# A change to a kernel

A Trainium2 kernel in raw Bass. Each change is traced through the code before it is run; then its result is given, and at the end why.

## The inputs

The reference program's inputs, by name, type and shape:

~~~text
x: float32 [6250, 256]
src: int32 [100000]
dst: int32 [100000]
L0_gnn_W0: float32 [256, 256]
L0_gnn_b0: float32 [256]
L0_gnn_g0: float32 [256]
L0_gnn_beta0: float32 [256]
L0_gnn_W1: float32 [256, 256]
L0_gnn_b1: float32 [256]
L0_gnn_g1: float32 [256]
L0_gnn_beta1: float32 [256]
L0_mix_w_qkv: float32 [768, 256, 5]
L0_mix_bn_gamma: float32 [768]
L0_mix_bn_beta: float32 [768]
L0_mix_w_dw: float32 [768, 1, 5]
L0_mix_w_pw: float32 [768, 32, 1]
L0_mix_w_res: float32 [256, 512, 1]
L0_mix_b_res: float32 [256]
L0_ffn_W_fx: float32 [256, 512]
L0_ffn_b_fx: float32 [512]
L0_ffn_W_x: float32 [256, 512]
L0_ffn_b_x: float32 [512]
L0_ffn_W_slice: float32 [64, 64]
L0_ffn_b_slice: float32 [64]
L0_ffn_W_q: float32 [64, 64]
L0_ffn_W_k: float32 [64, 64]
L0_ffn_W_v: float32 [64, 64]
L0_ffn_W_out: float32 [512, 256]
L0_ffn_b_out: float32 [256]
L0_ffn_temperature: float32 [1, 8, 1, 1]
~~~

## The kernel

This version passes the check below. Parts that the changes do not touch are left out, as marked.

~~~python
import concourse.bass as bass
from concourse import mybir
from contextlib import ExitStack
F32 = mybir.dt.float32
BF16 = mybir.dt.bfloat16
I32 = mybir.dt.int32
U16 = mybir.dt.uint16
ALU = mybir.AluOpType
ACT = mybir.ActivationFunctionType
AX = mybir.AxisListType
N, D = 6250, 256
P = 128
PT, NT = 125, 50
E = 100000
EQ = E // PT
NCK = 8
PADKEY = 480.0
GRP = 8
NGA = 784
NGRP = NGA // GRP
QS = 4
QS_LOG = 2
NSL = 992
NQ = NSL // QS
SUM_BANKS = ((3, 4, 5, 7), (6, 7))
QUADS_A_TILE = 5
SUMMED = 34
EQ_RING = 4
NSG = NSL // GRP
NPK = 3
# ... lines 31 to 36 stand in the diff
AHEAD = 2
XR = 4
SLOTS = 2 * (NM - 1) + 13
CH3 = 3 * D
NG = 16
H, HD, G = 8, 64, 64
HG = H * G
LN_EPS = 1e-5
MAXN = 0.9999899864196777
ATANH_MAXN = 6.102372169494629
PARTS = (slice(0, 112), slice(112, PT))
def rows_dma(eng, dst, src, sem):
    for p in PARTS:
        eng.dma_start(dst[p], src[p]).then_inc(sem, 16)
GRAM_TILES = dict(zip([(level, back) for level in range(8, 14) for back in range(2)],
                      ((0, 1), (1, 6), (6, 8), (8, 13), (13, 16), (16, 21), (21, 25), (25, 30), (30, 35), (35, 40), (40, 45), (45, 50))))
HIN = 6
# ... lines 54 to 58 left out
Y_TILES = dict(zip(Y_ENDS, zip([Y_FIRST] + list(Y_ENDS.values()), Y_ENDS.values())))
# ... lines 60 to 68 left out
assert sum(GROUPS) == NT
STAGES = ("W", "N", "M", "L", "D", "C", "Q", "V", "X", "Z", "R", "S", "B", "H", "T", "U", "O")
AFTER = {"O": "W", "T": "U", "H": "T", "B": "H", "X": "Z", "D": "C", "L": "D", "M": "L", "N": "M", "W": "N", "R": "S", "Q": "V"}
PE_COST = {"O": 1.2, "W": 1.6, "L": 2.1, "D": 0.6, "H": 1.6, "T": 0.6}
DVE_COST = {"N": 1.6, "M": 1.4, "X": 1.9, "Z": 1.0, "S": 1.3, "V": 1.3, "B": 0.45, "U": 0.5, "R": 0.2, "Q": 0.4}
# ... lines 74 to 80 left out
LATE_TICKS = {"U": (184, 191, 194, 199, 204, 209, 214, 219, 224, 229, 234, 239, 244, 247),
# ... lines 82 to 94 left out
              "N": (216, 220, 221, 225, 230, 232, 237, 241, 245, 245, 247, 249, 250, 253),
              "W": (220, 221, 224, 227, 231, 234, 239, 242, 247, 247, 248, 250, 251, 254),
              "O": (226, 227, 231, 232, 240)}
def second_layer_plan():
    starts = [sum(GROUPS[:g]) for g in range(len(GROUPS))]
    group_of = [g for g, n in enumerate(GROUPS) for _ in range(n)]
    at, nxt, plan = {}, {st: 0 for st in STAGES}, []
# ... lines 102 to 106 left out
    while nxt["O"] < NT:
# ... lines 108 to 110 left out
        for st in STAGES + tuple(CLOSE_STAGES if close else ""):
            while nxt[st] < counts[st]:
# ... lines 113 to 121 left out
                if any(at.get(one, tick + 1) > latest for one in need):
                    break
                if st in room and k >= room[st][0] and at.get((room[st][1], k - room[st][0]), tick) >= tick:
# ... lines 125 to 127 left out
                if st not in "SRVQ" and k and tick - at[st, k - 1] < (EVEN_PACE if tick < EVEN_UNTIL else 1):
# ... lines 129 to 132 left out
                at[st, k] = tick
# ... lines 134 to 154 left out
    for tick, items in late.items():
        left = sorted(items, key=lambda item: (first_tile(item), ORDER_IN_TICK.index(item[0])))
        while left:
            item = next(item for item in left if not any(one in left for one in needed(*item)))
            left.remove(item)
            plan[tick].append(item)
    return plan[:max(late) + 3], at, starts
PLAN, AT, GROUP_START = second_layer_plan()
FLAT = [item for items in PLAN for item in items]
LOGITS_AHEAD = {k: sum(st == "L" for st, _ in FLAT[:FLAT.index(("O", k))]) for k in range(TURNS_FROM)}
TURNS_AHEAD = {k: sum(st == "O" for st, _ in FLAT[:FLAT.index(("L", k))]) for k in range(NT)}
BANK_READS = {item: n + 1 for n, item in enumerate([i for i in FLAT if i[0] in "THD"])}
FIRST_GROUPS = [10, 10, 10, 10, 5, 3, 1, 1]
FIRST_START = [sum(FIRST_GROUPS[:g]) for g in range(len(FIRST_GROUPS))]
ROOTS = {item: n + 1 + 1 + len(FIRST_GROUPS) for n, item in enumerate([i for i in FLAT if i[0] in "SV"])}
def moved_at(tick):
    before = lambda n, lo, hi: PLAN[tick - n] if lo <= tick - n < min(hi, len(PLAN)) else []
# ... lines 172 to 178 left out
Z_FROM, Z_EACH = 112, 5
def scaled_halves():
    at, half = [], Z_FROM
    for g, n in enumerate(FIRST_GROUPS):
        half = max(half, VAR_HALF[g] + 2)
        for _ in range(n):
            if at[-Z_EACH:] == [half] * Z_EACH:
                half += 1
            at.append(half)
    return at
# ... lines 189 to 191 left out
GROUP_OF = [g for g, n in enumerate(GROUPS) for _ in range(n)]
def group_tiles(g):
    return slice(GROUP_START[g], GROUP_START[g] + GROUPS[g])
class Order:
    def __init__(self, eng, sem):
        self.eng, self.sem, self.count = eng, sem, 0
    def link(self, ins):
        ins.then_inc(self.sem, 1)
        self.count += 1
        self.eng.wait_ge(self.sem, self.count)
# ... lines 202 to 210 left out
    def turn(self):
        self.eng.sem_clear(self.sem)
# ... lines 213 to 224 left out
def at_slot(i, k):
    t, odd = divmod(i - k, 2)
# ... lines 227 to 229 left out
def window(step, slot):
    for half in range(max(HALVES, SLOTS)):
        if half < HALVES:
            step(half)
        if half < SLOTS:
            slot(half)
def live(i, lag, n=NT):
    if isinstance(i, int):
        return i - lag if 0 <= i - lag < n else None
    return i - lag
def gps_kernel(nc, a, out):
    ctx = ExitStack()
    with ctx:
        def sb(name, shape, dt=F32):
            return ctx.enter_context(nc.sbuf_tensor(name, shape, dt))
        def sem(name):
            return ctx.enter_context(nc.semaphore(name))
        x_d = a["x"].rearrange("(p t) c -> p t c", t=NT)
        x2_d = nc.dram_tensor("x2_rows", (N, D), F32, kind="Internal").ap().rearrange("(p t) c -> p t c", t=NT)
        out_d = out.rearrange("(p t) c -> p t c", t=NT)
# ... lines 250 to 255 stand in the diff
        nodes = nodes_all[0:PT, :].rearrange("p (t c) -> p t c", c=D)
        big = whole[:, NT * 257:]
        ffw = whole[0:PT, 0:2 * NT * 257].rearrange("p (h t c) -> p t h c", h=2, c=257)[:, :, :, 0:D]
        turned = whole[:, 0:2 * NT * 257].rearrange("p (h t c) -> p t h c", h=2, c=257)[:, :, :, 0:2 * PT]
# ... lines 260 to 267 stand in the diff
        arena_b = sb("arena_b", [P, 16 * 257 + 2 * GRP * PT])
        def carve(arena, at, shape, dt=F32, parts=P):
            n = 1
            for s in shape:
                n *= s
            words = n if dt in (F32, I32) else (n + 1) // 2
            v = arena[0:parts, at:at + words]
            if dt != F32:
                v = v.bitcast(dt)
            if len(shape) == 2:
                v = v.rearrange("p (a b) -> p a b", b=shape[1])
            elif len(shape) == 3:
                v = v.rearrange("p (a b c) -> p a b c", b=shape[1], c=shape[2])
            return v, at + words
        keys, o = carve(arena_a, 0, [2, NCK * P])
        e_src, o = carve(arena_a, o, [EQ], I32, PT)
        code, o = carve(arena_a, o, [EQ], I32, PT)
        reach, _ = carve(arena_a, o - EQ, [NGRP], I32, NT)
        reach_f, _ = carve(arena_a, o - EQ + NGRP, [NGRP], F32, NT)
        idle_f, _ = carve(arena_a, o - EQ + 2 * NGRP, [NGRP], F32, NT)
        bins, o = carve(arena_a, 4750 - 7 * (NT + 1), [7, NT + 1])
        assert o <= 4750
        s_dst, o = carve(arena_a, 0, [NGA], I32)
        s_row, o = carve(arena_a, o, [NSL])
        assert o <= 2 * NCK * P - 2 * (NQ // PACK)
        slot_row, o = carve(arena_a, 2 * NCK * P, [NSL], I32, 1)
        need_row, o = carve(arena_a, o, [2, NQ], U16, 1)
        tile_row, o = carve(arena_a, o, [NQ], F32, 1)
        pack_row, _ = carve(arena_a, 2 * NCK * P - 2 * (NQ // PACK), [NQ // PACK], I32, 1)
        free_row, o = carve(arena_a, o, [2, NGRP], U16, 1)
        assert o <= 4750 - 7 * (NT + 1)
        free_end = o
        away, _ = carve(arena_b, 0, [GRP, PT])
        tcmp, _ = carve(arena_b, 0, [NSL], F32, NT)
        place, _ = carve(arena_b, NSL, [NSL])
        pick, _ = carve(arena_b, 2 * NSL, [NPK, NSL])
        bin_f, _ = carve(arena_b, 2 * NSL, [EQ], F32, PT)
        counted, o = carve(arena_b, 2 * NSL + EQ, [EQ], F32, PT)
        bin_b, o = carve(arena_b, o, [EQ], BF16, PT)
        ident_b, o = carve(arena_b, o, [PT + 1], BF16, PT)
        ident_b = ident_b[:, 0:PT]
        sizes, o = carve(arena_b, o, [3, NT])
        assert o <= 5 * NSL
        eq_ring = [carve(arena_b, 2 * NSL + EQ + k * EQ // 2, [EQ], BF16, PT)[0] for k in range(2)]
        eq_ring += [carve(arena_a, NCK * P + k * EQ // 2, [EQ], BF16, PT)[0] for k in range(2)]
        wstage, _ = carve(arena_b, 5 * NSL, [2, 2, D])
        split_f, o = carve(arena_b, 5 * NSL, [(NCK - 1) * P])
        shift_col, o = carve(arena_b, o, [P], F32, NT)
        minus_p, o = carve(arena_b, o, [P], F32, NT)
        assert o <= 16 * 257 + 2 * GRP * PT
        split_i = keys.bitcast(I32)
        gam, o = carve(arena_b, 16 * 257 + 2 * GRP * PT - 2 * D, [D], F32, PT)
# ... lines 320 to 328 left out
        bins_i = sb("bins_i", [P, 2, NT + 1], I32)
        tile_cols = sb("tile_cols", [NT, 6])
        pair_end, last_step, first_less, tile_quads, idle_before = (tile_cols[:, k:k + 1] for k in (0, 2, 3, 4, 5))
        lane = sb("lane", [P, 1], I32)
        block_id = sb("block_id", [P, NCK], I32)
        sign = sb("sign", [P, 7])
        sign_b = sb("sign_b", [P, 3, NCK])
        flip = sb("flip", [P, 6])
        flip_b = sb("flip_b", [P, 4, NCK])
# ... lines 338 to 343 left out
        split, wa = carve(big, 0, [4, CH3], F32, 3)
        split_bf, wa = carve(big, wa, [3, CH3], BF16, 3)
        wqkv, wa = carve(big, wa, [2, CH3])
        wqkv_flat = big[:, wa - 2 * CH3:wa]
        wblock, wa = carve(big, wa, [6, P])
        wblock_flat = big[:, wa - 6 * P:wa]
        wres, wa = carve(big, wa, [4, D])
        wres_flat = big[:, wa - 4 * D:wa]
        bres, wa = carve(big, wa, [D], F32, PT)
        qbias3, wa = carve(big, wa, [CH3], BF16, 3)
        wres_stage, wa = carve(big, wa, [2, 2 * D])
        bn_gam, wa = carve(big, wa, [CH3])
        bn_bet, wa = carve(big, wa, [CH3])
        pw_stage, wa = carve(big, wa, [6, 32])
        pw_turned, wa = carve(big, wa, [6, 32])
        dw_stage, wa = carve(big, wa, [6, 5])
        assert wa <= NT * 257
        hin, _ = carve(big, NT * 257, [HIN, 257], F32, PT)
        y_ring, wa = carve(big, NT * 257 + HIN * 257, [Y_PARTS * Y_PART, D], F32, PT)
        yT_ring, wa = carve(big, wa, [4, PT])
        assert wa <= NT * 257 + 6 * 5 * D
        wq_stage, wa = carve(big, NT * 257, [6, 5 * D])
        prod, wa = carve(big, wa, [4, CH3])
        chunk_row, _ = carve(big, wa, [NSL], F32, 1)
        cov, wa = carve(big, wa, [2, D])
        mu, wa = carve(big, wa, [D])
        muT, wa = carve(big, wa, [2])
        offT, wa = carve(big, wa, [2])
        off_row, wa = carve(big, wa, [D], F32, 1)
        assert wa <= NT * 257 + NT * D
        e_tmp, wa = carve(big, NT * 257 + 6 * 5 * D, [2, EQ], I32, PT)
        less, _ = carve(big, wa, [NT, NT], BF16)
        upper, wa = carve(big, NT * 257 + 6 * 5 * D + 4 * CH3 + 2 * D + D + 4 + D, [NCK * P // 2])
        assert wa <= NT * 257 + NT * D
# ... lines 378 to 383 left out
        junk, o = carve(nodes_all, o, [2 * CH3], F32, PT)
        hin_w, o = carve(nodes_all, o, [2, D], F32, PT)
        ft, o = carve(nodes_all, o, [2, D], F32, PT)
        assert o <= NT * D
        wqkv_w, o = carve(arena_b, 2 * D + 4 * PT, [2, CH3])
        wqkv_w_flat = arena_b[:, o - 2 * CH3:o]
        wblock_w, o = carve(arena_b, o, [6, P])
        wblock_w_flat = arena_b[:, o - 6 * P:o]
        wres_w, o = carve(arena_b, o, [4, D])
        wres_w_flat = arena_b[:, o - 4 * D:o]
        bres_w, o = carve(arena_b, o, [D], F32, PT)
        qbias_w, o = carve(arena_b, o, [CH3], BF16, 3)
        b0_row, o = carve(arena_b, o, [D], F32, PT)
        assert o <= 16 * 257 + 2 * GRP * PT - 2 * D
        away_b, o = carve(arena_b, 0, [GRP, PT], BF16)
        u_two, o = carve(arena_b, o, [2, D], F32, PT)
# ... lines 400 to 413 stand in the diff
        wxT, o = carve(nodes_all, o, [4, D])
        lsplit, o = carve(nodes_all, o, [4, HG], F32, 3)
        lsplit_bf, o = carve(nodes_all, o, [3, HG], BF16, 3)
        lbrow, o = carve(nodes_all, o, [HG], F32, 3)
        bo_row, o = carve(nodes_all, o, [D], F32, 3)
        gb_row, o = carve(nodes_all, o, [D], F32, 3)
        turned_cols, o = carve(nodes_all, o, [P], F32, NT)
        assert o <= NT * D
        w_fx, o = carve(arena_a, 0, [2, HG])
        w_out, o = carve(arena_a, o, [H, D], F32, HD)
        b_fx, o = carve(arena_a, o, [HG], F32, 1)
        beta_row, o = carve(arena_a, o, [HG], F32, 1)
        assert o <= 4750
        m_out, _ = carve(arena_b, 16 * 257 + 2 * GRP * PT - 4 * D, [4, D])
        x2_all = mixo
        tok, o = carve(arena_b, 0, [4, 257])
# ... lines 430 to 437 left out
        assert o <= 16 * 257 + 2 * GRP * PT - 4 * D
# ... lines 439 to 447 left out
        few = sb("few", [PT, NT], I32)
# ... lines 449 to 452 left out
        order_row = sb("order_row", [1, NT], I32)
        ps = ctx.enter_context(nc.psum_tensor("ps", [P, 8, 512], F32))
        sems = {}
        def s(name):
            if name not in sems:
                sems[name] = sem(name)
            return sems[name]
        sort_buf = {}
        at = 1 + sum(range(1, 8))
        for level in range(8, 18):
            sort_buf[level] = ((at + 1) % 2, (at + 1 + level - 7) % 2)
            at += 1 + (level - 7) + 7
        def run_halves(v, width, gap):
            g = v[:, 0:width].rearrange("p (g c) -> p g c", c=2 * gap)
            return g[:, :, 0:gap], g[:, :, gap:2 * gap]
        def tile_numbers(engine):
            held = {}
            def tile_of(k):
                part = k // 16
                if part not in held:
                    held.clear()
                    _, held[part] = nc.values_load_multi_w_load_instructions(
                        order_row[0:1, part * 16:min(part * 16 + 16, NT)], [engine], min_val=0, max_val=NT - 1,
# ... lines 476 to 481 stand in the diff
        def first_rows_stored(engine):
            for g in range(NT // 10):
                engine.wait_ge(s(f"x1_stored{g}"), 160)
        def all_mix_stored(engine):
            engine.wait_ge(s("mix_tiles_done"), 1)
            for par in range(2):
                engine.wait_ge(s(f"mix_stored{par}"), 16 * parity_count(NM - 1 - (NM - 1 - par) % 2))
        block = ctx.enter_context(nc.Block())
        @block.sync
        def _(sp):
            sp.dma_start(e_src, a["src"].rearrange("(p c) -> p c", c=EQ)).then_inc(s("edges_loaded"), 16)
            sp.dma_start(code, a["dst"].rearrange("(p c) -> p c", c=EQ)).then_inc(s("edges_loaded"), 16)
            for k in range(5):
                rows_dma(sp, nodes[:, 10 * k:10 * k + 10, :], x_d[:, 10 * k:10 * k + 10, :], s(f"nodes_back{k}"))
            for l in range(2):
                sp.dma_start(wstage[:, l, :, :], a[f"L0_gnn_W{l}"].rearrange("(b p) d -> p b d", p=P)).then_inc(s("gw_loaded"), 16)
            sp.dma_start(wq_stage, a["L0_mix_w_qkv"].rearrange("(j p) c k -> p j (c k)", p=P)).then_inc(s("wq_loaded"), 16)
            mix = lambda name: a[f"L0_mix_{name}"]
            ffn = lambda name: a[f"L0_ffn_{name}"]
            for dst, src in ((wres_stage, mix("w_res").rearrange("(b p) c k -> p b (c k)", p=P)),
# ... lines 502 to 506 left out
                sp.dma_start(dst, src).then_inc(s("small_loaded"), 16)
            for dst, src in ((w_small[0:HD, 0, :], ffn("W_slice")),
                             (w_small[HD:P, 0, :], ffn("W_slice")),
                             (w_small[0:HD, 1, :], ffn("W_q")),
                             (w_small[0:HD, 2, :], ffn("W_k")),
                             (w_small[0:HD, 3, :], ffn("W_v")),
                             (b_x8[:, :], ffn("b_x").rearrange("(h c) -> h c", c=HD)),
                             (b_sl[:, :], ffn("b_slice").partition_broadcast(3)),
                             (inv_temp[:, :], ffn("temperature").rearrange("a h b c -> (a h b c)").partition_broadcast(P))):
                sp.dma_start(dst, src).then_inc(s("ffn_loaded"), 16)
            def store_xn(k):
                sp.wait_ge(s("xn_ready"), 10 * (k + 1))
                rows_dma(sp, xn_d[:, 10 * k:10 * k + 10, :], nodes[:, 10 * k:10 * k + 10, :], s("xn_stored"))
            def store_y(k):
                sp.wait_ge(s("xw_kept"), Y_PART * (k + 1))
                rows_dma(sp, table_d[0][:, Y_PART * k:Y_PART * (k + 1), :],
                         y_ring[:, Y_PART * (k % Y_PARTS):Y_PART * (k % Y_PARTS + 1), :], s(f"y_stored{k % Y_PARTS}"))
# ... lines 524 to 535 stand in the diff
                sp.dma_start(dst, a[src].partition_broadcast(PT)).then_inc(s("gamma_loaded"), 16)
            def free_slots(l, first):
                _, quads_before = nc.values_load_multi_w_load_instructions(
                    free_row[0:1, l, first:first + 16], [mybir.EngineType.SP], min_val=1, max_val=2 * NQ,
                    skip_runtime_bounds_check_because="a sum of clamped counts, held to one or more by a maximum before it is stored")
                return quads_before
            for first in range(0, NGRP - RG, 16):
                quads_before = free_slots(0, first)
                for grp in range(first, min(first + 16, NGRP - RG)):
# ... lines 545 to 550 stand in the diff
            all_mix_stored(sp)
            sp.wait_ge(s("z_ready"), NT)
            sp.dma_start(gam, a["L0_gnn_g1"].partition_broadcast(PT)).then_inc(s("gamma_loaded"), 16)
            sp.dma_start(bet, a["L0_gnn_beta1"].partition_broadcast(PT)).then_inc(s("gamma_loaded"), 16)
            sp.dma_start(wx_stage, ffn("W_x").rearrange("(k p) n -> p k n", p=P)).then_inc(s("first_ffn_loaded"), 16)
# ... lines 556 to 561 stand in the diff
                for grp in range(first, min(first + 16, NGRP - RG)):
# ... lines 563 to 568 stand in the diff
            for dst, src in ((w_fx, ffn("W_fx").rearrange("(k p) n -> p k n", p=P)),
                             (w_out, ffn("W_out").rearrange("(h c) n -> c h n", c=HD)),
                             (b_fx, ffn("b_fx").rearrange("(o n) -> o n", o=1))):
                sp.dma_start(dst, src).then_inc(s("ffn_loaded"), 16)
            for par in range(2):
                sp.wait_ge(s(f"x2_stored{par}"), 16 * (NT // 2))
            for k in range(5):
                rows_dma(sp, x2_all[:, 10 * k:10 * k + 10, :], x2_d[:, 10 * k:10 * k + 10, :], s(f"nodes_back{k}"))
            tile_of = tile_numbers(mybir.EngineType.SP)
            for k in range(NT):
                tile = tile_of(k)
                sp.wait_ge(s("out_ready"), k + 1)
                for p in PARTS:
                    sp.dma_start(out_d[p, tile, :], x2_all[p, k, :].unsqueeze(1)).then_inc(s("out_stored"), 16)
            sp.wait_ge(s("out_stored"), 32 * NT)
            sp.wait_ge(s("xn_stored"), 160)
            y_all_stored(sp)
            first_rows_stored(sp)
        @block.gpsimd
        def _(pool):
# ... lines 589 to 594 left out
            po.link(pool.memset(ident[:, :], 0.0))
            po.link(pool.affine_select(out=ident[:, :], in_=ident[:, :], compare_op=ALU.not_equal, fill=1.0, base=0,
                                       pattern=[[-1, P]], channel_multiplier=1))
            po.link(pool.iota(iota_row[:, :], [[1, PT]], **iota))
            po.link(pool.iota(tcmp, [[1, NSL]], **iota))
            po.link(pool.memset(minus_p, -float(P)))
            po.link(pool.memset(counts[:, 0:1], 0.0))
            po.link(pool.iota(lane[:, :], [[0, 1]], base=0, channel_multiplier=1))
            po.link(pool.iota(block_id[:, :], [[1, NCK]], base=0, channel_multiplier=0))
            po.link(pool.iota(place[:, 0:(NSL // P) * P], [[0, NSL // P], [1, P]], base=0, channel_multiplier=-1, allow_small_or_imprecise_dtypes=True))
            po.link(pool.iota(place[:, (NSL // P) * P:NSL], [[1, NSL % P]], base=0, channel_multiplier=-1, allow_small_or_imprecise_dtypes=True))
            pool.sem_inc(s("consts_set"), 1)
            pool.wait_ge(s("prods_ready"), 1)
            po.link(pool.iota(chunk_row, [[1, NSL]], base=1, channel_multiplier=0, allow_small_or_imprecise_dtypes=True))
            pool.sem_inc(s("consts_set"), 1)
            def gather_group(l, grp):
# ... lines 611 to 617 stand in the diff
                        bass.IndirectOffsetOnAxis(ap=s_dst[:, n:n + 1], axis=0)).then_inc(s(f"gathered{slot}"), 16)
            for l in range(2):
                if l == 0:
                    pool.wait_ge(s("dst_ready"), 1)
                    pool.wait_ge(s("ring_free"), 1)
                    y_all_stored(pool)
                else:
                    pool.wait_ge(s("ring_free"), 2)
                    first_rows_stored(pool)
                for grp in range(NGRP):
                    gather_group(l, grp)
        @block.scalar
        def _(act):
            ao = Order(act, s("act_order"))
            act.wait_ge(s("bins_ready"), 1)
            act.wait_ge(s("consts_set"), 1)
# ... lines 634 to 652 left out
            def normalize(first, stop):
                for t in range(first, stop):
# ... lines 655 to 667 left out
            def keep_tiles(level, back):
                if (level, back) in Y_TILES:
                    first, stop = Y_TILES[level, back]
                    turned, made = y_banks(level, back)
                    for t in range(first, stop + 1):
                        if t < stop:
                            keep_turned(t, turned)
                        if t > first:
# ... lines 676 to 686 left out
            for level in range(8, 18):
                gap = 1 << (level - 8)
                blocks = NCK - 1 if level <= 14 else NCK
# ... lines 690 to 710 left out
                if level == 13:
                    act.wait_ge(s("stats_made"), STATS["gram"])
                    act.activation(offT.unsqueeze(2), ps[:, 6:8, D:257], ACT.Copy, scale=1.0 / N).then_inc(s("off_ready"), 1)
                    act.activation(cov, ps[:, 6:8, 0:D], ACT.Copy, scale=1.0 / N).then_inc(s("cov_ready"), 1)
# ... lines 715 to 720 left out
            act.activation(split_f, split_i[:, 1, 0:(NCK - 1) * P], ACT.Copy).then_inc(s("halves_ready"), 1)
# ... lines 722 to 726 left out
            for l in range(2):
                def first_half(grp):
                    for k in range(GRP // 2):
                        act.activation(away_b[:, k, :], iota_row[:, :], ACT.Abs, bias=s_row[:, grp * GRP + k:grp * GRP + k + 1])
                def onehots(grp, rest=False, l=l):
                    made = (grp - RG + 1) * (GRP // QS) + NQ * l
# ... lines 733 to 735 left out
                    for k in range(GRP // 2 if rest else 0, GRP):
                        ins = act.activation(far[:, k, :], iota_row[:, :], ACT.Abs, bias=s_row[:, grp * GRP + k:grp * GRP + k + 1])
                    ao.link(ins)
                    ao.link(act.activation(onehot[:, GRP * (grp % RG):GRP * (grp % RG + 1), :], far, ACT.Relu, scale=-1.0, bias=ones[:, 0:1]))
# ... lines 740 to 810 left out
                act.wait_ge(s("rows_ready"), 2)
                act.wait_ge(s("ring_free"), l + 1)
                if l == 0:
                    y_all_stored(act)
                    act.wait_ge(s("xn_stored"), 160)
                y_tile, store_tile = tile_numbers(mybir.EngineType.Activation), tile_numbers(mybir.EngineType.Activation)
# ... lines 817 to 854 left out
                x1_tile, base_tile = tile_numbers(mybir.EngineType.Activation), tile_numbers(mybir.EngineType.Activation)
# ... lines 856 to 877 left out
                def second_step(st, k):
# ... lines 879 to 891 left out
                    if st == "Z":
# ... lines 893 to 895 left out
                        act.activation(th_ring[:, k % 2, :], acc[:, k, 0:D], ACT.Tanh).then_inc(s("tanh_done"), 1)
# ... lines 897 to 902 left out
                    if st == "D":
# ... lines 904 to 906 left out
                        act.activation(xlT_ring, ps[:, 5, 0:2 * PT].rearrange("p (k c) -> p k c", k=2), ACT.Copy).then_inc(s("bank5_read"), 1)
# ... lines 908 to 913 left out
                if l == 0:
                    load_rows(0)
                    load_rows(1)
                    for grp in range(AHEAD):
                        onehots(grp)
# ... lines 919 to 928 left out
                else:
                    factor_root()
                    for grp in range(AHEAD):
                        onehots(grp)
                    first_rows_stored(act)
# ... lines 934 to 947 left out
                    assert all(st not in "UX" for items in PLAN[-2:] for st, k in items)
# ... lines 949 to 980 left out
        def _(pe):
# ... lines 982 to 1006 left out
            for n in range(12):
                k, j = divmod(n, 6)
# ... lines 1009 to 1012 left out
            for n in range(8):
                k, b = divmod(n, 2)
# ... lines 1015 to 1020 left out
            def keep_busy(bank, n, width=4 * P):
                for _ in range(n):
# ... lines 1023 to 1037 left out
            def y_tiles(first, stop, turned, made):
                for t in range(first, stop + 1):
                    if t < stop:
                        turn_tile(t, turned)
                    if t > first:
# ... lines 1043 to 1091 left out
            for level in range(8, 18):
                blocks = NCK - 1 if level <= 14 else NCK
# ... lines 1094 to 1111 left out
                if level == 17:
                    blocks = NCK - 1
                    pe.matmul(ps[0:1, 3, 3 * P:3 * P + NGRP], ones[0:NT, 0:1], reach_f, start=True, stop=True)
# ... lines 1115 to 1146 left out
            pe.wait_ge(s("halves_ready"), 1)
            for j in range((NSL + P - 1) // P):
                ns = slice(j * P, min(j * P + P, NSL))
                at = ps[:, 4 + j // 4, j % 4 * P:j % 4 * P + ns.stop - ns.start]
                back = [k for k in range(NPK) if 0 <= j - k < NCK - 1]
                pe.matmul(at, minus_p, tcmp[:, ns], start=True, stop=False)
                for k in back:
                    mm = pe.matmul(at, split_f[:, (j - k) * P:(j - k + 1) * P], pick[:, k, ns], start=False, stop=(k == back[-1]))
            mm.then_inc(s("pairs_made"), 1)
            pe.wait_ge(s("weights_moved"), 5)
            pe.wait_ge(s("rows_ready"), 2)
            for l in range(2):
                pe.wait_ge(s("agg_added_credit"), l + 1)
                loaded = {}
                def products(half):
                    for q in (2 * half, 2 * half + 1):
# ... lines 1163 to 1170 stand in the diff
                    loaded["slots"], loaded["needs"] = slots, needs
                def quad_of(at, l=l):
                    r, k = divmod(at, ROUND // QS)
                    if k == 0:
                        load_numbers(r)
                    slots, needs = loaded["slots"], loaded["needs"]
                    q, banks, width = at + NQ * l, SUM_BANKS[l], 257 - l
                    if k * QS % GRP == 0:
                        pe.wait_ge(s("onehot_ready"), 2 * r + k * QS // GRP + 1 + NSG * l)
                    pe.wait_ge(s("landed"), needs[k])
                    if at >= len(banks):
                        pe.wait_ge(s("agg_added"), q - len(banks) + 1)
                    for n in range(QS):
                        mm = pe.matmul(ps[0:PT, banks[at % len(banks)], 0:width], onehot[:, ROUND * (r % 2) + QS * k + n, :],
                                       gat[:, bass.ds(slots[QS * k + n], 1), 0:width].squeeze(), start=(n == 0), stop=(n == QS - 1))
# ... lines 1186 to 1252 left out
                def set_up(tick):
# ... lines 1254 to 1265 left out
                    if tick == 2:
                        pe.wait_ge(s("first_ffn_loaded"), 48)
                        for n in range(8):
                            j, k = divmod(n, 2)
# ... lines 1270 to 1281 left out
                def second_step(st, k):
# ... lines 1283 to 1303 left out
                    if st == "L":
# ... lines 1305 to 1310 left out
                        for n in range(2):
                            mm = pe.matmul(ps[0:PT, 4, :], xlT_ring[:, n, :], wc[:, n, :], start=False, stop=(n == 1))
# ... lines 1313 to 1399 left out
        def _(dve):
            do = Order(dve, s("dve_order"))
            link = do.link
            bit_i = bins_i[:, 0, 0:NCK]
            dve.wait_ge(s("consts_set"), 1)
            for j in range(7):
                link(dve.tensor_scalar(bins_i[:, 1, j:j + 1], lane[:, :], j, 1, ALU.arith_shift_right, ALU.bitwise_and))
            link(dve.tensor_scalar(sign[:, :], bins_i[:, 1, 0:7], 2.0, -1.0, ALU.mult, ALU.add))
            link(dve.tensor_tensor(flip[:, :], sign[:, 0:6], sign[:, 1:7], ALU.mult))
            for j in range(3):
                link(dve.tensor_scalar(bit_i, block_id[:, :], j, 1, ALU.arith_shift_right, ALU.bitwise_and))
# ... lines 1411 to 1417 left out
            link(dve.scalar_tensor_tensor(out=bin_f, in0=quot, scalar=-float(NT), in1=e_src, op0=ALU.mult, op1=ALU.add))
# ... lines 1419 to 1422 left out
            for t in range(SUMMED, NT):
                link(dve.tensor_scalar(eq_ring[2 + t % 2], bin_b, float(t), 0.0, ALU.is_lt, ALU.add, accum_out=counts[0:PT, t:t + 1]))
            do.mark(dve.memset(counts[0:PT, NT:NT + 1], float(EQ)))
            do.wait()
            dve.sem_inc(s("counts_ready"), 1)
            def take_ranks():
# ... lines 1429 to 1443 left out
                for t in range(NT):
                    if t >= EQ_RING:
                        dve.wait_ge(s("eq_used"), t - EQ_RING + 1)
                    dve.tensor_scalar(eq_ring[t % EQ_RING], bin_b, float(t), rank[0:PT, t:t + 1], ALU.is_equal, ALU.mult).then_inc(s("eq_made"), 1)
                    if t == EQ_RING:
# ... lines 1449 to 1452 left out
                        link(dve.tensor_scalar(perm[:, :], iota_row[0:NT, 0:NT], rank_cols[:, 1:2], None, ALU.is_equal))
# ... lines 1454 to 1458 left out
                link(dve.tensor_tensor(keys.bitcast(I32)[0:PT, 0, 0:EQ], bin_i, code, ALU.bitwise_or))
# ... lines 1460 to 1506 left out
            dve.tensor_scalar(c0, c2, float(D), 1e-30, ALU.mult, ALU.max).then_inc(s("norm2_ready"), 1)
# ... lines 1508 to 1532 left out
            width = (NCK - 1) * P
# ... lines 1534 to 1603 left out
            for level in range(8, 18):
                blocks = NCK - 1 if level <= 14 else NCK
# ... lines 1606 to 1615 left out
                assert cur == sort_buf[level][0]
# ... lines 1617 to 1629 left out
                assert cur == sort_buf[level][1]
                dve.sem_inc(s("columns_merged"), 1)
                if level == 15:
# ... lines 1633 to 1637 left out
                    do.mark(dve.tensor_scalar(ceil_i, quads_to, float(P - 1), None, ALU.add))
# ... lines 1639 to 1646 left out
                    do.mark(dve.tensor_scalar(ceil_i[:, T], quads[:, T], float(QS - 1), None, ALU.add))
                    do.mark(dve.tensor_tensor(held[:, 0:NT], floor_i[:, 0:NT], quads[:, T], ALU.add))
                    do.mark(dve.memset(held[:, NT:NT + 1], float(NGA)))
                    do.mark(dve.tensor_scalar(first7[:, T], floor_i[:, 0:NT], -float(GRP - 1), None, ALU.add))
# ... lines 1651 to 1655 left out
                    do.mark(dve.tensor_scalar(idle[:, T], bin_id[:, T], float(QUADS_A_TILE), None, ALU.mult))
                    do.mark(dve.memset(quads_to[:, NT:NT + 1], float(NQ)))
                    do.mark(dve.tensor_scalar(held, held, 1.0, None, ALU.max))
                    do.wait()
                    link(dve.tensor_tensor_scan(quads_to[:, NT - 1:0:-1], moved[:, NT:1:-1], idle[:, NT - 1:0:-1], float(NQ), ALU.add, ALU.min))
# ... lines 1661 to 1664 left out
                    link(dve.tensor_scalar(quads_to, quads_to, float(QS), None, ALU.mult))
# ... lines 1666 to 1669 left out
                if level == 16:
# ... lines 1671 to 1673 left out
                    link(dve.tensor_scalar(reach, iota_row[0:NT, 0:NGRP], float(GRP), first_less, ALU.mult, ALU.subtract))
# ... lines 1675 to 1696 left out
            link(dve.tensor_scalar(s_dst, keys.bitcast(I32)[:, 1, 0:NGA], 8191, None, ALU.bitwise_and))
            dve.sem_inc(s("dst_ready"), 1)
            y_all_stored(dve)
            link(dve.memset(gat[:, :, D:257], 1.0))
            dve.engine_nop().then_inc(s("ring_free"), 1)
            dve.wait_ge(s("tiles_made"), 1)
            halved = lambda ap: ap.rearrange("p (k c) -> p k c", k=2)
            do.mark(dve.tensor_scalar(tile_row, ps[0:1, 5, 0:NQ], float(NT - 1), None, ALU.min))
            do.mark(dve.tensor_tensor(halved(pick[:, 0, :]), ps[:, 6:8, 0:NSL // 2], halved(place), ALU.is_equal))
            dve.wait_ge(s("columns_turned"), 20)
            width = (NCK - 1) * P
            turned = ps[:, 2:4, :].rearrange("p a b -> p (a b)").bitcast(I32)[:, 0:width]
            dve.tensor_scalar(split_i[:, 1, 0:width], turned, 13, 8191, ALU.arith_shift_right, ALU.bitwise_and).then_inc(s("halves_split"), 1)
            for k in range(1, NPK):
                do.mark(dve.scalar_tensor_tensor(out=halved(pick[:, k, :]), in0=ps[:, 6:8, 0:NSL // 2], scalar=-float(k * P), in1=halved(place),
                                                 op0=ALU.add, op1=ALU.is_equal))
            do.wait()
            dve.sem_inc(s("picks_made"), 1)
            dve.wait_ge(s("tiles_made"), 2)
            dve.wait_ge(s("consts_set"), 2)
            link(dve.scalar_tensor_tensor(out=halved(chunk_row), in0=ps[0:1, 6:8, 0:NSL // 2], scalar=-1.0, in1=halved(chunk_row), op0=ALU.mult, op1=ALU.add))
            link(dve.scalar_tensor_tensor(out=halved(chunk_row), in0=ps[0:1, 0:2, 0:NSL // 2], scalar=bins[0:1, 5, 0:1], in1=halved(chunk_row), op0=ALU.add, op1=ALU.min))
            in_word = lambda ap, k: ap.rearrange("p (w c) -> p w c", c=PACK)[:, :, k]
            for k in (2, 1, 0):
                link(dve.scalar_tensor_tensor(out=in_word(tile_row, k), in0=in_word(tile_row, k + 1), scalar=64.0, in1=in_word(tile_row, k),
                                              op0=ALU.mult, op1=ALU.add))
            do.mark(dve.tensor_scalar(slot_row, chunk_row, -1.0, None, ALU.add))
            last_of_quad = chunk_row.rearrange("p (q c) -> p q c", c=QS)[:, :, QS - 1]
            for l in range(2):
# ... lines 1726 to 1732 stand in the diff
            link(dve.memset(acc[:, 32:NT, :], 0.0))
            dve.wait_ge(s("pairs_made"), 1)
            dve.wait_ge(s("halves_ready"), 1)
            link(dve.tensor_scalar(s_row, ps[:, 4:6, :].rearrange("p a b -> p (a b)")[:, 0:NSL], -1.0, None, ALU.mult))
            dve.sem_inc(s("rows_ready"), 1)
            def clear_rows(g):
                dve.wait_ge(s(f"x1_stored{g}"), 160)
                link(dve.memset(acc[:, 10 * g:10 * g + 10, :], 0.0))
            for l in range(2):
                if l == 0:
                    link(dve.memset(acc[:, 0:16, :], 0.0))
                    dve.wait_ge(s("weights_moved"), 5)
                    link(dve.memset(acc[:, 16:32, :], 0.0))
                else:
                    dve.engine_nop().then_inc(s("ring_free"), 1)
                    all_mix_stored(dve)
# ... lines 1749 to 1754 left out
                def addition(at, l=l):
                    if at % (16 * PACK) == 0:
                        _, loaded = nc.values_load_multi_w_load_instructions(
                            pack_row[0:1, at // PACK:min(at // PACK + 16, NQ // PACK)], [mybir.EngineType.DVE], min_val=0, max_val=64 ** PACK - 1,
                            skip_runtime_bounds_check_because="four tile numbers of six bits, each held to NT - 1 by a minimum")
                        words[:] = loaded
                    q, banks, width = at + NQ * l, SUM_BANKS[l], 257 - l
                    word = words[at // PACK % 16]
                    to = acc[:, bass.ds(((word >> (6 * (at % PACK))) & 63).with_bounds(min_val=0, max_val=NT - 1), 1), 0:width]
# ... lines 1764 to 1766 left out
                    dve.tensor_tensor(to, ps[0:PT, banks[at % len(banks)], 0:width].unsqueeze(1), to, ALU.add).then_inc(s("agg_added"), 1)
# ... lines 1768 to 1830 left out
                def add_bias(k):
                    if k == 0:
                        dve.wait_ge(s("gamma_loaded"), 48)
                    row = x1_ring[:, k % X1_RING, :]
                    dve.wait_ge(s(f"x1_row{k % X1_RING}"), 16 * (k // X1_RING + 1))
                    do.mark(dve.tensor_tensor(row, row, b0_row, ALU.add))
# ... lines 1837 to 1904 left out
                def second_step(st, k, tick):
                    row = acc[:, k, 0:D]
                    if st == "U":
# ... lines 1908 to 1911 left out
                        dve.scalar_tensor_tensor(out=u_two[:, k % 2, :], in0=row, scalar=rdeg[:, k:k + 1], in1=x1_ring[:, k % X1_RING, :],
                                                 op0=ALU.mult, op1=ALU.add).then_inc(s("u_ready"), 1)
                    if st == "B":
                        dve.wait_ge(s("bank5_read"), BANK_READS["H", k])
                        do.mark(dve.bn_stats(lnst[:, k, :], row))
# ... lines 1917 to 1929 left out
                    if st == "Z":
                        link(dve.scalar_tensor_tensor(out=row, in0=row, scalar=mean[:, k:k + 1], in1=gam, op0=ALU.subtract, op1=ALU.mult))
                        dve.scalar_tensor_tensor(out=row, in0=row, scalar=cols[:, 2, k:k + 1], in1=bet, op0=ALU.mult, op1=ALU.add).then_inc(s("z_ready"), 1)
                    if st == "X":
# ... lines 1934 to 1938 left out
                        do.mark(dve.scalar_tensor_tensor(out=row, in0=th_ring[:, k % 2, :], scalar=1.0, in1=row, op0=ALU.add, op1=ALU.mult))
                        do.wait()
                        dve.tensor_tensor(row, row, base, ALU.add).then_inc(s("x2_made"), 1)
                        dve.wait_ge(s("x2_made"), k + 1)
                        do.mark(dve.bn_stats(lnst[:, k, :], row))
# ... lines 1944 to 1952 left out
                    if st == "N":
# ... lines 1954 to 1997 left out
def kernel(**inputs):
# ... lines 1999 to 2004 left out
    for name, value in inputs.items():
        value = _np.ascontiguousarray(value)
        arrays[f"in_{name}_dram"] = value
        args[name] = nc.dram_tensor(f"in_{name}_dram", value.shape, _mybir.dt.from_np(value.dtype), kind="ExternalInput").ap()
    out = nc.dram_tensor("out_0_dram", (N, D), _mybir.dt.float32, kind="ExternalOutput").ap()
# ... lines 2010 to 2012 left out
~~~

## The check

Each version is built for the chip and then run in the instruction-level simulator with its race detector on. The run must end, and the outputs must be finite and agree with the reference within bounds. A version can fail by a data race, a semaphore race, a deadlock, NaN or inf, wrong values, a read of memory that it has not written, or a refusal by the build. The simulator fills memory that was never written with NaN and refuses most reads of bytes that still belong to an earlier tile. The race detector takes semaphore waits and drains, with what follows from them, as order. Queue order serves between TensorE's matmuls and transposes, except in the row-tile case below; on another engine it does not order a compute instruction's write after an earlier compute instruction's read, whatever the distance. It also counts as data races, when nothing orders them, two engines on one PSUM bank and 32-partition quadrant, reads included; two matmuls from different row tiles of one tiling mode into one bank and quadrant; and two Pool instructions in which different Q7 cores both read or both write the same 16 partitions, the cores being counted from each operand's start partition. A wait on an engine's compute instruction covers its earlier compute instructions. Most reads of SBUF or PSUM bytes last written under another tensor's name are refused, padding included.

## Change 1, to the kernel above

~~~diff
--- before.py
+++ after.py
@@ -31,6 +31,11 @@
 ROUND = 16
 PACK = 4
 RG = 4
+FED_EVERY = 64
+FED_CHUNKS = NGA // FED_EVERY
+FED_SLOT = RG * GRP
+FED_GROUPS = FED_EVERY // GRP
+FED_BATCH = 16
 UNR = 5
 NM = NT
 HALVES = 2 * NSL // ROUND
@@ -250,6 +255,7 @@
         table = [nc.dram_tensor(f"table{l}", (N, D), F32, kind="Internal").ap() for l in range(2)]
         table_d = [t.rearrange("(p t) c -> p t c", t=NT) for t in table]
         xn_d = nc.dram_tensor("xn_rows", (N, D), F32, kind="Internal").ap().rearrange("(p t) c -> p t c", t=NT)
+        fed_d = nc.dram_tensor("fed_numbers", (FED_CHUNKS, P), I32, kind="Internal").ap()
         mix_d = nc.dram_tensor("mix_rows", (N, D), F32, kind="Internal").ap().rearrange("(p t) c -> p t c", t=NT)
         whole = sb("whole", [P, 3 * NT * 257])
         nodes_all = whole[:, 0:NT * D]
@@ -260,8 +266,8 @@
         acc = big[0:PT, 0:NT * 257].rearrange("p (t c) -> p t c", c=257)
         mixo = big[0:PT, NT * 257:NT * 257 + NT * D].rearrange("p (t c) -> p t c", c=D)
         ring_at = NT * 257
-        gat = big[:, ring_at:ring_at + RG * GRP * 257].rearrange("p (k c) -> p k c", c=257)
-        hot_at = ring_at + RG * GRP * 257
+        gat = big[:, ring_at:ring_at + (FED_SLOT + 1) * 257].rearrange("p (k c) -> p k c", c=257)
+        hot_at = ring_at + (FED_SLOT + 1) * 257
         onehot = big[:, hot_at:hot_at + RG * GRP * PT].rearrange("p (k c) -> p k c", c=PT)
         assert hot_at + RG * GRP * PT <= NT * 257 + NT * D
         arena_a = sb("arena_a", [P, 4750])
@@ -400,14 +406,15 @@
         uT_two, o = carve(arena_b, o, [4, PT])
         wc, o = carve(arena_b, o, [2, HG])
         xl_ring, o = carve(arena_b, o, [XL_RING, 257], F32, PT)
-        xlT_ring, o = carve(arena_b, o, [2, PT])
+        th_ring, o = carve(arena_b, o, [2, D], F32, PT)
         x_ring, o = carve(arena_b, o, [BASE_RING, D], F32, PT)
         mix_ring, o = carve(arena_b, o, [BASE_RING, D], F32, PT)
         assert o <= 16 * 257 + 2 * GRP * PT - 2 * D
-        th_ring, o = carve(big, hot_at + RG * GRP * PT, [2, D], F32, PT)
+        xlT_ring, o = carve(big, hot_at + RG * GRP * PT, [2, PT])
         assert o <= 2 * NT * 257
         x1_ring, o = carve(arena_a, free_end, [X1_RING, D], F32, PT)
         by_rank, o = carve(arena_a, o, [NT], F32, PT)
+        fed_rows, o = carve(arena_a, o, [P], I32, FED_CHUNKS)
         assert o <= 4750
         wx_stage, o = carve(nodes_all, 20 * D, [2, HG])
         wxT_flat = nodes_all[:, o:o + 4 * D]
@@ -476,6 +483,8 @@
                         skip_runtime_bounds_check_because="a tile's number, a sum of one-hot products")
                 return bass.ds(held[part][k % 16], 1)
             return tile_of
+        def gathered_by_pool(grp):
+            return GRP - 1 if grp % FED_GROUPS == FED_GROUPS - 1 else GRP
         def y_all_stored(engine):
             for j in range(Y_PARTS):
                 engine.wait_ge(s(f"y_stored{j}"), 32 * len(range(j, NT // Y_PART, Y_PARTS)))
@@ -524,12 +533,38 @@
             for store, k in ((store_xn, 0), (store_y, 0), (store_y, 1), (store_xn, 1), (store_y, 2), (store_xn, 2), (store_y, 3),
                              (store_xn, 3), (store_xn, 4), (store_y, 4), (store_y, 5), (store_y, 6), (store_y, 7), (store_y, 8), (store_y, 9)):
                 store(k)
-            sp.wait_ge(s("rows_ready"), 1)
+            def feed_rows(l, batch):
+                j, first = divmod(batch * FED_BATCH, P)
+                _, rows = nc.values_load_multi_w_load_instructions(
+                    fed_rows[j:j + 1, first:first + FED_BATCH], [mybir.EngineType.SP], min_val=0, max_val=N - 1,
+                    skip_runtime_bounds_check_because="thirteen bits of a key that hold the number of a row")
+                for n in range(FED_BATCH):
+                    p = first + n
+                    sp.dma_start(gat[p:p + 1, FED_SLOT, 0:D], table[l][bass.ds(rows[n], 1), :]).then_inc(s("fed"), 16)
+            def feed_behind(l, grp):
+                j, at = divmod(grp + 1, FED_GROUPS)
+                if j < FED_CHUNKS and at < FED_GROUPS - 1:
+                    for batch in (0, 1) if at == 0 else (at + 1,):
+                        feed_rows(l, j * (P // FED_BATCH) + batch)
             def tell_landed(l, grp):
                 slot = grp % RG
-                per_layer = (NGRP - slot + RG - 1) // RG
-                sp.wait_ge(s(f"gathered{slot}"), (grp // RG + 1 + per_layer * l) * (16 * GRP))
+                of_slot = range(slot, NGRP, RG)
+                landed = lambda groups: 16 * sum(gathered_by_pool(g) for g in groups)
+                sp.wait_ge(s(f"gathered{slot}"), landed(range(slot, grp + 1, RG)) + l * landed(of_slot))
+                if gathered_by_pool(grp) < GRP:
+                    sp.wait_ge(s("fed"), 16 * P)
+                    sp.sem_clear(s("fed"))
                 sp.sem_inc(s("landed"), GRP)
+            sp.wait_ge(s("dst_ready"), 1)
+            fed_of = s_dst.rearrange("p (g c) -> p g c", c=GRP)[:, FED_GROUPS - 1:FED_GROUPS * FED_CHUNKS:FED_GROUPS, GRP - 1]
+            sp.dma_start(fed_d.rearrange("j p -> p j"), fed_of, allow_slow_non_contiguous=True).then_inc(s("numbers_out"), 16)
+            sp.wait_ge(s("numbers_out"), 16)
+            sp.dma_start(fed_rows, fed_d).then_inc(s("numbers_back"), 16)
+            sp.wait_ge(s("numbers_back"), 16)
+            sp.wait_ge(s("ring_free"), 1)
+            y_all_stored(sp)
+            feed_behind(0, -1)
+            sp.wait_ge(s("rows_ready"), 1)
             tell_landed(0, 0)
             sp.wait_ge(s("rows_ready"), 2)
             for dst, src in ((b0_row, "L0_gnn_b0"), (gam, "L0_gnn_g0"), (bet, "L0_gnn_beta0")):
@@ -545,6 +580,7 @@
                     tell_landed(0, grp + 1)
                     sp.wait_ge(s("agg_made"), quads_before[grp - first])
                     sp.sem_inc(s("slots_free"), 1)
+                    feed_behind(0, grp)
             for grp in range(NGRP - RG + 1, NGRP):
                 tell_landed(0, grp)
             sp.wait_ge(s("agg_added"), NQ)
@@ -556,6 +592,9 @@
             sp.dma_start(bo_row, ffn("b_out").partition_broadcast(3)).then_inc(s("first_ffn_loaded"), 16)
             sp.dma_start(gb_row, a["L0_gnn_b1"].partition_broadcast(3)).then_inc(s("first_ffn_loaded"), 16)
             sp.wait_ge(s("ffn_loaded"), 8 * 16)
+            sp.wait_ge(s("ring_free"), 2)
+            first_rows_stored(sp)
+            feed_behind(1, -1)
             tell_landed(1, 0)
             for first in range(0, NGRP - RG, 16):
                 quads_before = free_slots(1, first)
@@ -563,6 +602,7 @@
                     tell_landed(1, grp + 1)
                     sp.wait_ge(s("agg_made"), quads_before[grp - first])
                     sp.sem_inc(s("slots_free"), 1)
+                    feed_behind(1, grp)
             for grp in range(NGRP - RG + 1, NGRP):
                 tell_landed(1, grp)
             sp.wait_ge(s("agg_made"), 2 * NQ)
@@ -611,7 +651,7 @@
                 slot = grp % RG
                 if grp >= RG:
                     pool.wait_ge(s("slots_free"), (grp - RG + 1) + (NGRP - RG) * l)
-                for k in range(GRP):
+                for k in range(gathered_by_pool(grp)):
                     n = grp * GRP + k
                     pool.indirect_dma_start(
                         gat[:, GRP * slot + k, 0:D], None, table[l],
@@ -1163,8 +1203,8 @@
                         quad_of(q)
                 def load_numbers(r, l=l):
                     _, slots = nc.values_load_multi_w_load_instructions(
-                        slot_row[0:1, r * ROUND:(r + 1) * ROUND], [mybir.EngineType.PE], min_val=0, max_val=RG * GRP - 1,
-                        skip_runtime_bounds_check_because="five bits of a number")
+                        slot_row[0:1, r * ROUND:(r + 1) * ROUND], [mybir.EngineType.PE], min_val=0, max_val=FED_SLOT,
+                        skip_runtime_bounds_check_because="five bits of a number, plus one where all six are set")
                     _, needs = nc.values_load_multi_w_load_instructions(
                         need_row[0:1, l, r * (ROUND // QS):(r + 1) * (ROUND // QS)], [mybir.EngineType.PE], min_val=1, max_val=2 * NGA,
                         skip_runtime_bounds_check_because="a chunk's number plus one, held to the tile's last by a minimum")
@@ -1726,7 +1766,10 @@
                 do.mark(dve.tensor_scalar(need_row[:, l, :], last_of_quad, float(NGA * l), None, ALU.add))
                 do.mark(dve.tensor_scalar(free_row[:, l, :], ps[0:1, 3, 3 * P:3 * P + NGRP], 1.0, float(NQ * l), ALU.max, ALU.add))
             do.wait()
+            fed_step = chunk_row.bitcast(I32)
+            link(dve.tensor_scalar(fed_step, slot_row, FED_EVERY - 1, None, ALU.bitwise_and))
             link(dve.tensor_scalar(slot_row, slot_row, RG * GRP - 1, None, ALU.bitwise_and))
+            link(dve.scalar_tensor_tensor(out=slot_row, in0=fed_step, scalar=float(FED_EVERY - 1), in1=slot_row, op0=ALU.is_equal, op1=ALU.add))
             link(dve.tensor_copy(pack_row, in_word(tile_row, 0)))
             dve.sem_inc(s("rows_ready"), 1)
             scaled_weights()
~~~

### Trace

1. Hunks in order.
- Constants: `FED_EVERY` 64, `FED_CHUNKS` 784//64 = 12, `FED_SLOT` 32, `FED_GROUPS` 8, `FED_BATCH` 16.
- New DRAM `fed_d` (12, 128) I32.
- `gat` grows from 32 to 33 slots, so `hot_at` and `onehot` move by 257 words.
- `th_ring` moves from `big` to `arena_b`; `xlT_ring` moves from `arena_b` to `big` after `onehot`. `fed_rows` is added to `arena_a`.
- `gathered_by_pool`: 7 chunks for groups 7, 15, ..., 95, else 8.
- SP: `feed_rows`, `feed_behind`, a new `tell_landed`, semaphores `fed`, `numbers_out`, `numbers_back`, and new waits in both layers.
- Pool: fewer gathers. PE: slot bound 32. DVE: `fed_step` and the adjusted `slot_row`.

2. Space in `big`, in words. `ring_at` = 12850. `gat` ends at 12850 + 33·257 = 21331. `onehot` adds 32·125 = 4000 and ends at 25331, against a limit of 25650. `xlT_ring` is 2·125 = 250 and ends at 25581, against 25700. Both asserts hold. `th_ring` (512) would have reached 25843, which explains the exchange.

3. Space in the arenas. `free_end` = 2048 + 992 + 248 + 248 + 98 = 3634. Then come `X1_RING`·256, 50 and 128, against 4750, so a ring of up to 3 fits. In `arena_b`, 500 + 512 + 500 + 1024 = 2536 words precede the rings, with 512 more for `th_ring` and a limit of 5600. `X1_RING`, `XL_RING` and `BASE_RING` are set in left-out lines, so neither total can be formed.

4. Which chunks does SP feed? `fed_of` takes groups `7:96:8`, which is 12 groups, at c = 7: chunks 63, 127, ..., 767. The shape is [128, 12] and `fed_d` viewed as `p j` is [128, 12]. SP waits `dst_ready` before reading `s_dst`, `numbers_out` 16 before reading `fed_d`, and `numbers_back` 16 before the register loads. The Trainium skill's DMA page makes the full increment the sign that data has landed, so this chain is ordered.

5. Is all of a chunk fed before its wait? `feed_behind(0, -1)`: `divmod(0, 8)` = (0, 0), batches 0 and 1. grp 0 gives batch 2, and so on to grp 5, which gives at = 6, batch 7. grp 6 first calls `tell_landed(0, 7)`, with 8·16 = 128 row DMAs issued, hence 2048 = `16 * P`. Middle trip, grp 7: (1, 0), batches 8 and 9, so `divmod(128, 128)` = (1, 0). Last chunk, j = 11: grp 87 to 93, and the loop covers grp up to 93. Group 95 is told in the closing loop. No count is short.

6. Can `fed` race on its clear? All 2048 increments are in when the wait passes, the only waiter is SP, and the next feed is issued later by SP. Ordered.

7. Is slot 32 free before it is overwritten? At grp = 7 SP has passed `agg_made >= quads_before[7]`, the same condition that releases group 7's ring slots, and its chunk 7 is chunk 63. Layer 0's first feed follows `ring_free` 1 and `y_all_stored(sp)`. Layer 1's follows `all_mix_stored(sp)`, `ring_free` 2 and `first_rows_stored(sp)`. The memset covers the ones column of slot 32 as well, and the feed writes columns 0:D only.

8. `gathered3`: groups 3 and 7 give 128 + 112 = 240 at grp 7. Pool issues 8 then 7 gathers of 16. They agree, and layer 1 adds the whole layer-0 sum.

9. Slot numbers. `fed_step` = chunk & 63. Chunk 63: 31 + 1 = 32. Chunk 31: 31 + 0. Chunk 783: 783 & 63 = 15, unchanged. `chunk_row` is reused only after `do.wait()` closes its readers, and each following op is linked. It lies at 12850 + 7680 + 3072 = 23602, under `onehot`; Act's printed waits ask `rows_ready` 2 while the reuse precedes increment 1. Integer in and integer out each have printed precedents with a float scalar. Sound.

10. `th_ring` in `arena_b` is kept apart from the rings beside it by consecutive carve. Its shape and writer (Tanh in stage Z) are unchanged.

11. `xlT_ring` in `big`, words 25331 to 25581: who else owns these bytes? `mixo` is `big[0:PT, 12850:25650]`, and `x2_all = mixo`. Offsets 12481 to 12731 fall in tiles 48 (12288..12543) and 49 (12544..12799). SP writes them at the end with `rows_dma(sp, x2_all[:, 10 * k:10 * k + 10, :], x2_d...)` for k = 4, on partitions 0 to 124.

12. What holds that reload back? SP waits `agg_made` 2·NQ, which closes `gat` and `onehot`, then `x2_stored0` and `x2_stored1` at 16·25. The latter mean that every x2 row is stored. The old tenant `th_ring` was covered by this: its reader, stage X, computes `(th + 1) * row` before `x2_made`, and the store needs that result.

13. Does it cover `xlT_ring`? Its writer is Act in stage D, `act.activation(xlT_ring, ps[:, 5, 0:2 * PT]...)`. Its reader is PE in stage L, `pe.matmul(ps[0:PT, 4, :], xlT_ring[:, n, :], wc...)`. These work on the normalized x2: stage X makes x2 and then `bn_stats(lnst...)`, the root stage V follows, then C, D, L. So D 49 and L 49 come after X 49, and the store of row 49 needs only X 49. No printed SP wait names `bank5_read`, an L result or anything later before the reload; `out_ready` is waited on only afterwards.

14. Could an indirect chain close it? `x2_stored` would have to be raised by a store issued after the last L. The issuing line is left out, but x2 is stored tile by tile under two parity semaphores from `x2_made` onward, which gives no dependence on D 49's write or on L 49. A DMA is ordered behind the accesses of other engines only by semaphores waited on by its issuer, with what follows from them, so SP's write is not ordered behind Act's write in D 49 or PE's read in L 49. The bytes overlap on 125 partitions.

15. Weighing. Feeding, counters, slots and the early waits close by their lines. The unseen ring sizes leave a smaller chance of a space assert at build. The leading fault is the moved `xlT_ring`: the reload of x2 tiles 48 and 49 has no order against the last D writes and L reads. The race detector should report this; the values could be damaged too, but the race would be reported first.

Verdict before the run: it fails with a data race (chance of passing: 14 in 100).

### Result

The version failed with a data race.

~~~text
RaceCondition: Single-core race (core 0)
WRITE(whole) without proper synchronization with prior op READ(whole) which is PE instruction #4928, but this WRITE is only synchronized with PE instructions through #4926. The current op is SDMA packets on HWDGE queue of SP (qSPDynamicHW) engines 0,1,2,3,4,5,6,7,8,9,10,11,12,13,14,15 (#3152 on engine 0).
Prior Instruction I-66263 :  PE Matmult out=[dt.float32@ps_set+2048:[[4096, 125], [1, 512]]] in=[dt.float32@arena_b_set+1512:[[6112, 128], [1, 512]], dt.float32@whole_set+38181:[[38550, 128], [1, 125]]] start_tensor_calc=False stop_tensor_calc=False tile_size=(128, 128) tile_position=(0, 0) 
Current Instruction I-23080 :  SP DMACopy out=[dt.float32@whole_set+35940:[[38550, 112], [1, 2560]]] in=[dt.float32@x2_rows_set+10240:[[12800, 112], [1, 2560]]] queue=qSPDynamicHW mode=Copy oob_is_err=True cce_op=AluOpType.bypass single_packet=False ant_dge_precooked=True  update:S[nodes_back4]+=16
~~~

## Trying a fix

Step 13 found it: PE #4928 is a stage L matmul reading `xlT_ring` at 38181 = 12850 + 25331, while SP's `nodes_back4` reload writes 35940 to 38500, ordered only through PE #4926. SP needs a signal after the last L; DVE stage N, which follows M and L, can give it.

~~~diff
--- before.py
+++ after.py
@@ -614,4 +614,6 @@
                 sp.wait_ge(s(f"x2_stored{par}"), 16 * (NT // 2))
             for k in range(5):
+                if k == 4:
+                    sp.wait_ge(s("last_logits_read"), 1)
                 rows_dma(sp, x2_all[:, 10 * k:10 * k + 10, :], x2_d[:, 10 * k:10 * k + 10, :], s(f"nodes_back{k}"))
             tile_of = tile_numbers(mybir.EngineType.SP)
@@ -1947,4 +1949,6 @@
                         dve.sem_inc(s("wc_ready"), 1)
                 def second_step(st, k, tick):
+                    if (st, k) == ("N", NT - 1):
+                        dve.sem_inc(s("last_logits_read"), 1)
                     row = acc[:, k, 0:D]
                     if st == "U":
~~~

By N 49, DVE has passed M 49, which likely waits for L 49 before reading its logits, and L 49 itself follows Act's D 49. The increment therefore puts SP's last reload behind every access to `xlT_ring`. The risks are that M's wait stands in a left-out line, that some step up to N 49 needs `nodes_back4`, that one more semaphore does not fit, or that a later fault was hidden. The schedule makes the first two unlikely. Chance of passing: 80 in 100.

The patched version passed the check.

The run confirms that the added order closes the race and that no deadlock follows; the patched version was not run on a chip. The patch cures the fault. That M 49 waits for L 49 was a guess at left-out lines, which the pass supports. It holds back more than the ring needs: tiles 40 to 47 wait too, though the ring lies under 48 and 49. A signal on the last L's own matmul should serve as well, but was not run.

## Why change 1 failed

A DMA's write is ordered behind the accesses of other engines only by the semaphores that its issuer has waited on, with what follows from them. SP's waits for `x2_stored0` and `x2_stored1` reach stage X, and stages D and L of the same tile come later.

Before the change `th_ring` held the tail of `big`. Stage X reads it before raising `x2_made`, which the stores follow, so those waits protected it. `xlT_ring` lay in `arena_b`.

A chip is exposed too: by the Trainium skill's DMA page the DMA engines do not wait on semaphores, and any wait happens on the issuing sequencer before dispatch. In the failing version SP's printed waits before the reload name nothing that follows the last stage L, so the reload could replace stage L's operand, or a late stage D write could spoil the reloaded rows. Whether timing lets it happen is not run.

The trace in hindsight. The forecast was right. Steps 11 to 13 decided it, and they hold.

Step 14 rested on the left-out store lines; the race report supports its inference. Step 3 could not form totals. The build succeeding settles that `X1_RING` is at most 3, since 3634 + 768 + 50 + 128 = 4580, while a ring of 4 gives 4836 against 4750. It also closes the space doubt of step 15. The patched version keeps the feeding code and the exchanged rings, so steps 4 to 10 meet no objection in the simulator.

To carry over. When two buffers exchange places to make room, compare the new tenant's last read and write, not only its size, with the waits before the next write of those bytes: a wait on stored rows covered a buffer read before the store, but not one read by a later pipeline stage.
